# A change to a kernel

A Trainium2 kernel in Tile for eight cores. Each change is traced through the code before it is run; then its result is given, and at the end why.

## The reference

~~~python
import numpy as np
import jax
import jax.numpy as jnp
def _softmax(x, axis=-1):
    return jax.nn.softmax(x, axis=axis)
def _gelu(x):
    return jax.nn.gelu(x, approximate=True)
def _silu(x):
    return jax.nn.silu(x)
def _sigmoid(x):
    return jax.nn.sigmoid(x)
def _layernorm(x, axis=-1, eps=1e-05):
    m = jnp.mean(x, axis=axis, keepdims=True)
    v = jnp.var(x, axis=axis, keepdims=True)
    return (x - m) / jnp.sqrt(v + eps)
def _scatter_add(tgt, idx, src, axis=0):
    return tgt.at[idx].add(src)
def _segment_sum(src, seg, n):
    return jax.ops.segment_sum(src, seg, n)
kernel_name = 'mk_seq_preln_d1_jaxref_r4_85e362'
def setup_float32(seed: int=0):
    np.random.seed(seed)
    _w = jnp.asarray
    def _L0_attn_setup():
        import jax, jax.numpy as jnp
        import numpy as np
        B, S, D, H = (2, 512, 256, 16)
        HD = D // H
        key = jax.random.key(0)
        ks = jax.random.split(key, 5)
        return {'x': jax.random.normal(ks[0], (B, S, D), dtype=jnp.float32), 'qkv_w': jax.random.normal(ks[1], (3 * D, D), dtype=jnp.float32) * (1.0 / np.sqrt(D)), 'qkv_b': jax.random.normal(ks[2], (3 * D,), dtype=jnp.float32) * 0.02, 'proj_w': jax.random.normal(ks[3], (D, D), dtype=jnp.float32) * (1.0 / np.sqrt(D)), 'proj_b': jax.random.normal(ks[4], (D,), dtype=jnp.float32) * 0.02}
    _L0_attn_in = _L0_attn_setup()
    def _L0_ffn_setup():
        import jax, jax.numpy as jnp
        import numpy as np
        FP8_MAX = 448.0
        key = jax.random.key(0)
        k_x, k_w, k_b = jax.random.split(key, 3)
        B, S, IN, OUT = (4, 2048, 256, 256)
        x = jax.random.normal(k_x, (B, S, IN), dtype=jnp.float32)
        w_fp32 = jax.random.normal(k_w, (OUT, IN), dtype=jnp.float32)
        weight_fp8 = w_fp32.astype(jnp.float8_e4m3fn).astype(jnp.float32)
        bias = jax.random.normal(k_b, (OUT,), dtype=jnp.float32)
        input_scale = jnp.ones((1,), dtype=jnp.float32)
        weight_scale = jnp.ones((1,), dtype=jnp.float32)
        return {'x': x, 'weight_fp8': weight_fp8, 'bias': bias, 'input_scale': input_scale, 'weight_scale': weight_scale}
    _L0_ffn_in = _L0_ffn_setup()
    _d = {'L0_attn_x': _L0_attn_in['x'], 'L0_attn_qkv_w': _L0_attn_in['qkv_w'], 'L0_attn_qkv_b': _L0_attn_in['qkv_b'], 'L0_attn_proj_w': _L0_attn_in['proj_w'], 'L0_attn_proj_b': _L0_attn_in['proj_b'], 'L0_ffn_weight_fp8': _L0_ffn_in['weight_fp8'], 'L0_ffn_bias': _L0_ffn_in['bias'], 'L0_ffn_input_scale': _L0_ffn_in['input_scale'], 'L0_ffn_weight_scale': _L0_ffn_in['weight_scale']}
    _x0 = _d['L0_attn_x']
    _d['L0_attn_x'] = jax.random.normal(jax.random.fold_in(jax.random.key(0), 1), (16, 512, 256), dtype=_x0.dtype)
    del _x0
    return _d
def reference_float32(L0_attn_x, L0_attn_qkv_w, L0_attn_qkv_b, L0_attn_proj_w, L0_attn_proj_b, L0_ffn_weight_fp8, L0_ffn_bias, L0_ffn_input_scale, L0_ffn_weight_scale):
    def _L0_attn_ref(x, qkv_w, qkv_b, proj_w, proj_b):
        import jax, jax.numpy as jnp
        import numpy as np
        B, S, D, H = (2, 512, 256, 16)
        HD = D // H
        b, s, d = x.shape
        qkv = jnp.einsum('bsd,ed->bse', x, qkv_w) + qkv_b
        qkv = qkv.reshape(b, s, 3, H, HD)
        q = jnp.transpose(qkv[:, :, 0], (0, 2, 1, 3))
        k = jnp.transpose(qkv[:, :, 1], (0, 2, 1, 3))
        v = jnp.transpose(qkv[:, :, 2], (0, 2, 1, 3))
        scale = 1.0 / jnp.sqrt(jnp.asarray(HD, dtype=x.dtype))
        scores = jnp.einsum('bhqe,bhke->bhqk', q, k) * scale
        attn = jax.nn.softmax(scores, axis=-1)
        out = jnp.einsum('bhqk,bhke->bhqe', attn, v)
        out = jnp.transpose(out, (0, 2, 1, 3)).reshape(b, s, d)
        out = jnp.einsum('bsd,ed->bse', out, proj_w) + proj_b
        return out
    def _L0_ffn_ref(x, weight_fp8, bias, input_scale, weight_scale):
        import jax, jax.numpy as jnp
        import numpy as np
        FP8_MAX = 448.0
        x_q = jnp.clip(x / input_scale, -FP8_MAX, FP8_MAX)
        x_dq = x_q.astype(jnp.float8_e4m3fn).astype(x.dtype) * input_scale
        w_dq = weight_fp8 * weight_scale
        out = jnp.einsum('bsi,oi->bso', x_dq, w_dq) + bias
        return out
    x = L0_attn_x
    x = x + _L0_attn_ref(_layernorm(x, axis=-1), L0_attn_qkv_w, L0_attn_qkv_b, L0_attn_proj_w, L0_attn_proj_b)
    x = x + _L0_ffn_ref(_layernorm(x, axis=-1), L0_ffn_weight_fp8, L0_ffn_bias, L0_ffn_input_scale, L0_ffn_weight_scale)
    return x
_drawn_inputs = setup_float32
def setup_float32(seed=0):
    import zlib
    import numpy as np
    out = dict(_drawn_inputs(seed))
    spreads = {}
    factors = {}
    for name, (base, spread) in spreads.items():
        noise = np.random.default_rng([zlib.crc32(name.encode()), seed]).standard_normal(out[name].shape)
        drawn = base * np.exp(spread * noise) if base else spread * noise
        out[name] = jnp.asarray(drawn.astype(out[name].dtype))
    for name, factor in factors.items():
        out[name] = (out[name] * factor).astype(out[name].dtype)
    return out
def setup_inputs():
    return {k: jnp.asarray(v).astype(jnp.bfloat16) for k, v in setup_float32(0).items()}
def reference(**inputs):
    out = reference_float32(**{k: v.astype(jnp.float32) for k, v in inputs.items()})
    return jax.tree.map(lambda v: v.astype(jnp.bfloat16), out)
~~~

## The kernel

This version passes the check below.

~~~python
from contextlib import ExitStack
import numpy as np
import concourse.bass as bass
from concourse import mybir
from concourse.masks import make_identity
F32 = mybir.dt.float32
I32 = mybir.dt.int32
BF16 = mybir.dt.bfloat16
ALU = mybir.AluOpType
ACTF = mybir.ActivationFunctionType
P = 128
S = 512
D = 256
H = 16
NB = 2
NT = S // P
GROUPS = [list(range(8))]
CHUNKS = [(0, 0, 2), (0, 2, 2), (1, 0, 2), (1, 2, 1), (1, 3, 1)]
def input_shard_spec():
    return {"L0_attn_x": (("core_a", "core_b", "hbm"), None, None)}
def kernel(tc, ins, outs):
    nc = tc.nc
    eng = mybir.EngineType
    with ExitStack() as es:
        const = es.enter_context(tc.sbuf_pool(name="const", bufs=1))
        every = [const.tile([P, 8, nq * D], BF16, name=f"every{c}") for c, (_, _, nq) in enumerate(CHUNKS)]
        cc = es.enter_context(
            tc.collective(replica_groups=GROUPS, shared_outs=[e[:] for e in every], sems=len(CHUNKS) + 1)
        )
        es.enter_context(tc.manual_schedule(engines={eng.PE, eng.Activation, eng.DVE, eng.Pool}))
        body(tc, nc, es, const, ins, outs[0], every, cc)
def body(tc, nc, es, const, ins, out, every, cc):
    work = es.enter_context(tc.sbuf_pool(name="work", bufs=2))
    small = es.enter_context(tc.sbuf_pool(name="small", bufs=4))
    ptp = es.enter_context(tc.sbuf_pool(name="ptp", bufs=8))
    psS = es.enter_context(tc.psum_pool(name="psS", bufs=3))
    psO = es.enter_context(tc.psum_pool(name="psO", bufs=1))
    psM = es.enter_context(tc.psum_pool(name="psM", bufs=1))
    x_d = ins["L0_attn_x"]
    bt = const.tile([P, P], BF16, name="bt")
    wqT = const.tile([P, 2, 4, 4, 32], BF16, name="wqT")
    nc.gpsimd.memset(wqT[:, 0, 0, 0, 0:2], 0.0)
    zeros = const.tile([P, S], BF16, name="zeros")
    nc.gpsimd.memset(zeros[:, 0:2], 0.0)
    nc.vector.memset(zeros[:], 0.0)
    nc.vector.memset(wqT[:], 0.0)
    nc.gpsimd.memset(bt[:], 0.0)
    x_sb = [const.tile([P, NT, D], BF16, name=f"x{b}") for b in range(NB)]
    wqkv = const.tile([P, 6, D], BF16, name="wqkv")
    wp = const.tile([P, 2, D], BF16, name="wp")
    wf = const.tile([P, 2, D], BF16, name="wf")
    w_d = ins["L0_attn_qkv_w"].rearrange("(c p) d -> p c d", p=P)
    xr = [x_d[b].rearrange("(p t) d -> p t d", p=P) for b in range(NB)]
    qb = ins["L0_attn_qkv_b"]
    nc.sync.dma_start(out=x_sb[0][:, 0:2, :], in_=xr[0][:, 0:2, :])
    nc.scalar.dma_start(out=wqkv[:, 0:4:2, :], in_=w_d[:, 0:4:2, :])
    nc.sync.dma_start(out=wqkv[:, 1:4:2, :], in_=w_d[:, 1:4:2, :])
    nc.sync.dma_start(out=x_sb[0][:, 2:4, :], in_=xr[0][:, 2:4, :])
    nc.sync.dma_start(out=wqkv[:, 4:6, :], in_=w_d[:, 4:6, :])
    for par in range(2):
        nc.sync.dma_start(
            out=bt[par:4:2, :].rearrange("G (i e) -> G i e", i=4)[:, :, 16 * par : 16 * par + 16],
            in_=qb[0:D].rearrange("(G i q e) -> q G i e", G=2, i=4, q=2)[par],
        )
    nc.sync.dma_start(out=bt[32:36, :], in_=qb[D : 3 * D].rearrange("(k p) -> k p", p=P))
    nc.sync.dma_start(out=wp[:], in_=ins["L0_attn_proj_w"].rearrange("(c p) d -> p c d", p=P))
    nc.sync.dma_start(out=wf[:], in_=ins["L0_ffn_weight_fp8"].rearrange("(c p) d -> p c d", p=P))
    pb_row = const.tile([1, 2, D], BF16, name="pb_row")
    nc.sync.dma_start(out=pb_row[:, 0, :], in_=ins["L0_attn_proj_b"].rearrange("(o d) -> o d", o=1))
    nc.sync.dma_start(out=pb_row[:, 1, :], in_=ins["L0_ffn_bias"].rearrange("(o d) -> o d", o=1))
    sc_in = const.tile([P, 2], BF16, name="sc_in")
    for i, n in enumerate(("L0_ffn_input_scale", "L0_ffn_weight_scale")):
        nc.sync.dma_start(out=sc_in[:, i : i + 1], in_=ins[n].rearrange("(o d) -> o d", o=1).to_broadcast([P, 1]))
    nc.sync.dma_start(out=x_sb[1][:], in_=xr[1])
    ident = const.tile([P, P], BF16, name="ident")
    make_identity(nc, ident[:])
    nhalf = const.tile([P, 8], F32, name="nhalf")
    nc.gpsimd.memset(nhalf[:], -0.5)
    ones = const.tile([P, P], BF16, name="ones")
    nc.gpsimd.memset(ones[:], 1.0)
    vaug = [const.tile([P, NT, H, 32], BF16, name=f"vaug{b}") for b in range(NB)]
    wkT = const.tile([P, 2, D], BF16, name="wkT")
    wvT = const.tile([P, 2, D], BF16, name="wvT")
    wpT = const.tile([P, 2, D], BF16, name="wpT")
    wfT = const.tile([P, 2, D], BF16, name="wfT")
    qT = [const.tile([P, 4, S], BF16, name=f"qT{b}") for b in range(NB)]
    kT = [const.tile([P, 2, S], BF16, name=f"kT{b}") for b in range(NB)]
    xn = [const.tile([P, NT, D], BF16, name=f"xn{b}") for b in range(NB)]
    xnT = [const.tile([P, 2, S], BF16, name=f"xnT{b}") for b in range(NB)]
    xb = [const.tile([P, NT, D], F32, name=f"xb{b}") for b in range(NB)]
    A = [const.tile([P, NT, D], BF16, name=f"A{b}") for b in range(NB)]
    R = const.tile([P, NB, NT, 4, 4], F32, name="R")
    bqk = const.tile([P, 36], F32, name="bqk")
    bv = const.tile([P, 2], BF16, name="bv")
    bias_bc = const.tile([P, 2, D], F32, name="bias_bc")
    cs = const.tile([P, 1], F32, name="cs")
    rin = const.tile([P, 1], F32, name="rin")
    cs_abs = const.tile([P, 1], F32, name="cs_abs")
    is2 = const.tile([P, 2], F32, name="is2")
    def ps(pool, tag, shape, dt=F32):
        return pool.tile(shape, dt, name=tag, tag=tag)
    def norm_stats(srcs, mv):
        sts = [small.tile([P, 6], F32, name="st") for _ in srcs]
        for st, s in zip(sts, srcs):
            nc.vector.bn_stats(out=st[:], in_=s)
        for i, st in enumerate(sts):
            nc.vector.bn_aggr(out=mv[:, i, :], in_=st[:])
    def rstd(mv, rs, n):
        nc.gpsimd.tensor_scalar(out=rs, in0=mv[:, :, 1], scalar1=1.0, scalar2=1e-5, op0=ALU.mult, op1=ALU.add)
        nc.gpsimd.tensor_tensor(out=rs, in0=rs, in1=nhalf[:, :n], op=ALU.pow)
    mv0 = [const.tile([P, 2, 2], F32, name=f"mv0_{i}") for i in range(4)]
    rs0 = [const.tile([P, 2], F32, name=f"rs0_{i}") for i in range(4)]
    def ln_stats(b, hf):
        i = 2 * b + hf
        norm_stats([x_sb[b][:, 2 * hf + u, :] for u in range(2)], mv0[i])
        rstd(mv0[i], rs0[i][:], 2)
    def ln_norm(b, hf):
        i = 2 * b + hf
        for u in range(2):
            nc.vector.tensor_scalar(
                out=xn[b][:, 2 * hf + u, :], in0=x_sb[b][:, 2 * hf + u, :], scalar1=mv0[i][:, u, 0:1],
                scalar2=rs0[i][:, u : u + 1], op0=ALU.subtract, op1=ALU.mult,
            )
    def ln_norm_pool(b, hf):
        i = 2 * b + hf
        nm = const.tile([P, 2], F32, name=f"nm{i}")
        nc.gpsimd.tensor_tensor(out=nm[:], in0=mv0[i][:, :, 0], in1=rs0[i][:], op=ALU.mult)
        nc.gpsimd.tensor_scalar(out=nm[:], in0=nm[:], scalar1=-1.0, scalar2=0.0, op0=ALU.mult, op1=ALU.add)
        for u in range(2):
            nc.gpsimd.tensor_scalar(
                out=xn[b][:, 2 * hf + u, :], in0=x_sb[b][:, 2 * hf + u, :], scalar1=rs0[i][:, u : u + 1],
                scalar2=nm[:, u : u + 1], op0=ALU.mult, op1=ALU.add,
            )
    def ln_T(b, ts, pool, tag):
        pt = ps(pool, tag, [P, 2, len(ts) * P], BF16)
        for u, t in enumerate(ts):
            for k in range(2):
                nc.tensor.transpose(pt[:, k, u * P : (u + 1) * P], xn[b][:, t, k * P : (k + 1) * P], ident[:])
        nc.vector.tensor_copy(xnT[b][:, :, ts[0] * P : (ts[-1] + 1) * P], pt[:])
    def proj_mm(dst, b, w, c0, n):
        kind, g = w
        for k in range(2):
            lhsT = wqT[:, k, g].rearrange("p i e -> p (i e)") if kind == "q" else wkT[:, k, g * P : (g + 1) * P]
            nc.tensor.matmul(
                dst, lhsT=lhsT, rhs=xnT[b][:, k, c0 : c0 + n], start=(k == 0), stop=(k == 1), skip_group_check=True
            )
    def proj_dst(b, w, c0, n):
        kind, g = w
        return (qT if kind == "q" else kT)[b][:, g, c0 : c0 + n], (bqk[:, g : g + 1] if kind == "q" else bqk[:, 32 + g : 33 + g])
    def qk(b, items):
        pq = ps(psM, "m", [P, S])
        o = 0
        for w, c0, n in items:
            proj_mm(pq[:, o : o + n], b, w, c0, n)
            o += n
        (k0, g0), c0, n = items[0]
        if len(items) == 2 and items[1][0] == (k0, g0 + 1) and k0 == "q":
            nc.vector.tensor_tensor(
                out=qT[b][:, g0 : g0 + 2, c0 : c0 + n], in0=pq[:].rearrange("p (g n) -> p g n", g=2),
                in1=bqk[:, g0 : g0 + 2].unsqueeze(2).to_broadcast([P, 2, n]), op=ALU.add,
            )
            return
        o = 0
        for w, c0, n in items:
            dst, bias = proj_dst(b, w, c0, n)
            nc.vector.tensor_scalar_add(dst, pq[:, o : o + n], bias)
            o += n
    def vproj(b, hf):
        vproj_evac(b, hf, vproj_mm(b, hf, psM, "m"))
    def vproj_mm(b, hf, pool, tag):
        pv = ps(pool, tag, [P, 2, D])
        for u in range(2):
            for k in range(2):
                t = 2 * hf + u
                nc.tensor.matmul(
                    pv[:, u, :], lhsT=xnT[b][:, k, t * P : (t + 1) * P], rhs=wvT[:, k, :], start=(k == 0),
                    stop=(k == 1), skip_group_check=True,
                )
        return pv
    def vproj_evac(b, hf, pv):
        nc.vector.tensor_copy(
            vaug[b][:, 2 * hf : 2 * hf + 2, :, 0:16], pv[:].rearrange("p t (h i) -> p t h i", i=16)
        )
    def w_T(pt, w, cs_):
        for k in range(2):
            for i, c in enumerate(cs_):
                nc.tensor.transpose(pt[:, k, i, :], w[:, c, k * P : (k + 1) * P], ident[:])
    def wpf_T():
        pt = ps(psM, "m", [P, 2, 2, 2, P], BF16)
        w_T(pt[:, 0], wp, (0, 1))
        w_T(pt[:, 1], wf, (0, 1))
        for i, wT in enumerate((wpT, wfT)):
            nc.vector.tensor_copy(wT[:].rearrange("p k e -> p (k e)"), pt[:, i].rearrange("p k c e -> p (k c e)"))
    rows = const.tile([1, 2, D], BF16, name="rows")
    rhi = const.tile([1, D], F32, name="rhi")
    def bias_rows():
        pv = ps(psM, "m", [1, D])
        for k in range(2):
            nc.tensor.matmul(pv[:], lhsT=bv[:, k : k + 1], rhs=wpT[:, k, :], start=(k == 0), stop=(k == 1))
        nc.vector.tensor_add(rhi[:], pv[:], pb_row[:, 0, :])
        nc.vector.tensor_copy(rows[:, 0, :], rhi[:])
        nc.vector.tensor_sub(rows[:, 1, :], rhi[:], rows[:, 0, :])
        sin32 = const.tile([P, 1], F32, name="sin32")
        nc.vector.tensor_copy(sin32[:], sc_in[:, 0:1])
        nc.vector.tensor_mul(cs[:], sc_in[:, 0:1], sc_in[:, 1:2])
        nc.vector.reciprocal(rin[:], sin32[:])
        isneg = const.tile([P, 1], F32, name="isneg")
        nc.vector.tensor_scalar(out=isneg[:], in0=sin32[:], scalar1=0.0, scalar2=-2.0, op0=ALU.is_lt, op1=ALU.mult)
        nc.vector.tensor_scalar_add(isneg[:], isneg[:], 1.0)
        nc.vector.tensor_mul(cs_abs[:], cs[:], isneg[:])
        nc.vector.tensor_mul(is2[:, 0:1], sin32[:], sin32[:])
        nc.vector.tensor_scalar_mul(is2[:, 1:2], is2[:, 0:1], 1e-5)
    def bias_all():
        pb = ps(psM, "m", [P, 2, D])
        for i, (lo, hi) in enumerate(((rows[:, 0, :], rows[:, 1, :]), (pb_row[:, 1, :], None))):
            nc.tensor.matmul(pb[:, i, :], lhsT=ones[0:1, :], rhs=lo, start=True, stop=hi is None, skip_group_check=True)
            if hi is not None:
                nc.tensor.matmul(pb[:, i, :], lhsT=ones[0:1, :], rhs=hi, start=False, stop=True, skip_group_check=True)
        nc.vector.tensor_copy(bias_bc[:], pb[:])
        add_bias(0)
    def add_bias(b):
        nc.gpsimd.tensor_tensor(
            out=xb[b][:], in0=x_sb[b][:], in1=bias_bc[:, 0:1, :].to_broadcast([P, NT, D]), op=ALU.add
        )
    rounds = []
    for c, (b, q0, nq) in enumerate(CHUNKS):
        kn = 4 // nq
        for g in range(4):
            for k0 in range(0, NT, kn):
                rounds.append((c, b, q0, nq, g, list(range(k0, k0 + kn))))
    NR = len(rounds)
    s_tiles, p_tiles = {}, {}
    o_tile = [None]
    warm_cols = {r: (256, 256) for r in (19, 20, 22, 24, 25, 26, 27, 28, 29, 30)}
    def scores(r):
        c, b, q0, nq, g, kts = rounds[r]
        ts = [ps(psS, "s", [P, 2, len(kts), nq * P]) for _ in range(2)]
        s_tiles[r] = ts
        for ki, kt in enumerate(kts):
            for j in range(4):
                nc.tensor.matmul(
                    ts[j // 2][:, j % 2, ki, :], lhsT=kT[b][32 * j : 32 * j + 32, g // 2, kt * P : (kt + 1) * P],
                    rhs=qT[b][32 * j : 32 * j + 32, g, q0 * P : (q0 + nq) * P], start=True, stop=True,
                    skip_group_check=True,
                )
    def exps(r):
        p_tiles[r] = []
        for t in s_tiles.pop(r):
            pT = ptp.tile(list(t.shape), BF16, name="pT", tag="pT")
            nc.scalar.activation(pT[:], t[:], ACTF.Exp, scale=0.25)
            p_tiles[r].append(pT)
    def pv(r):
        c, b, q0, nq, g, kts = rounds[r]
        ng = 4 if nq == 1 else 1
        if kts[0] == 0 and g % ng == 0:
            o = ps(psO, "o", [P, nq, ng, 4, 32])
            o_tile[0] = o
            nc.tensor.matmul(
                o[:].rearrange("p a g b c -> p (a g b c)"), lhsT=zeros[:, 0:P], rhs=zeros[:, 0 : nq * ng * P],
                start=True, stop=False, skip_group_check=True,
            )
        o = o_tile[0]
        for n in warm_cols.get(r, ()):
            nc.tensor.matmul(
                o[:].rearrange("p a g b c -> p (a g b c)")[:, 0:n], lhsT=zeros[:, 0:P], rhs=zeros[:, 0:n],
                start=False, stop=False, skip_group_check=True,
            )
        pts = p_tiles.pop(r)
        for j in range(4):
            for ki, kt in enumerate(kts):
                for q in range(nq):
                    nc.tensor.matmul(
                        o[:, q, g % ng, j, :], lhsT=pts[j // 2][:, j % 2, ki, q * P : (q + 1) * P],
                        rhs=vaug[b][:, kt, 8 * (g // 2) + 2 * j + g % 2, :], start=False, stop=(kt == NT - 1),
                        skip_group_check=True,
                    )
        if kts[-1] != NT - 1 or g % ng != ng - 1:
            return
        if ng == 1:
            rr = R[:, b, q0 : q0 + nq, g, :]
            nc.vector.reciprocal(rr, o[:, :, 0, :, 16])
            nc.vector.tensor_tensor(
                out=A[b][:, q0 : q0 + nq, P * (g // 2) : P * (g // 2) + P].rearrange(
                    "p t (j s i) -> p t j s i", s=2, i=16
                )[:, :, :, g % 2, :],
                in0=o[:, :, 0, :, 0:16], in1=rr.unsqueeze(3).to_broadcast([P, nq, 4, 16]), op=ALU.mult,
            )
        else:
            rr = R[:, b, q0, :, :]
            nc.vector.reciprocal(rr, o[:, 0, :, :, 16])
            for G in range(2):
                nc.vector.tensor_tensor(
                    out=A[b][:, q0, P * G : P * G + P].rearrange("p (j s i) -> p s j i", s=2, i=16),
                    in0=o[:, 0, 2 * G : 2 * G + 2, :, 0:16],
                    in1=rr[:, 2 * G : 2 * G + 2, :].unsqueeze(3).to_broadcast([P, 2, 4, 16]), op=ALU.mult,
                )
    def send(c, res, parts):
        b, q0, nq = CHUNKS[c]
        dst = out.rearrange("(r b) (p t) d -> b p r t d", b=NB, p=P)[b][:, :, q0 : q0 + nq, :]
        dst = dst.rearrange("p r t d -> p r (t d)")
        sems = [cc.sems[c + i] for i in range(len(parts))]
        for (p0, p1), sem in zip(parts, sems):
            inc = cc.remote_dma_broadcast_einops(
                every[c][p0:p1], res[p0:p1], remote_sem=sem, repeat="R p f -> S p R f"
            )
            cc.wait_inc(sem, inc, acquire=[every[c][p0:p1]])
        for p0, p1 in parts:
            nc.sync.dma_start(out=dst[p0:p1], in_=every[c][p0:p1])
    def post(c):
        b, q0, nq = CHUNKS[c]
        n = nq * P
        aT = work.tile([P, 2, n], BF16, name=f"aT{nq}")
        x1 = work.tile([P, nq, D], F32, name=f"x1{nq}")
        x1b = work.tile([P, nq, D], F32, name=f"x1b{nq}")
        y = work.tile([P, nq, D], F32, name=f"y{nq}")
        cc_ = work.tile([P, nq, D], F32, name=f"c{nq}")
        xq = work.tile([P, nq, D], BF16, name=f"xq{nq}")
        xqT = work.tile([P, 2, n], BF16, name=f"xqT{nq}")
        res = const.tile([P, nq, D], BF16, name=f"res{c}")
        def transposes(src, t0):
            pt = ps(psM, "m", [P, 2, n], BF16)
            for u in range(nq):
                for k in range(2):
                    nc.tensor.transpose(pt[:, k, u * P : (u + 1) * P], src[:, t0 + u, k * P : (k + 1) * P], ident[:])
            return pt
        def linear(lT, wT):
            pp = ps(psM, "m", [P, nq, D])
            for u in range(nq):
                for k in range(2):
                    nc.tensor.matmul(
                        pp[:, u, :], lhsT=lT[:, k, u * P : (u + 1) * P], rhs=wT[:, k, :], start=(k == 0),
                        stop=(k == 1), skip_group_check=True,
                    )
            return pp
        def s1():
            pt = transposes(A[b], q0)
            nc.vector.tensor_copy(aT[:], pt[:])
        mv = small.tile([P, nq, 2], F32, name=f"mv{nq}")
        rs = small.tile([P, nq], F32, name=f"rs{nq}")
        rs2 = small.tile([P, nq], F32, name=f"rsb{nq}")
        def s2():
            pp = linear(aT, wpT)
            nc.vector.tensor_add(x1[:], pp[:], xb[b][:, q0 : q0 + nq, :])
        def s2b():
            norm_stats([x1[:, u, :] for u in range(nq)], mv)
            rstd(mv, rs[:], nq)
            nc.gpsimd.tensor_tensor(out=rs2[:], in0=rs[:], in1=rin[:].to_broadcast([P, nq]), op=ALU.mult)
        def s3():
            for u in range(nq):
                nc.vector.tensor_scalar(
                    out=y[:, u, :], in0=x1[:, u, :], scalar1=mv[:, u, 0:1], scalar2=rs2[:, u : u + 1],
                    op0=ALU.subtract, op1=ALU.mult,
                )
        def s3b():
            nc.vector.tensor_scalar(
                out=cc_[:].bitcast(I32), in0=y[:].bitcast(I32), scalar1=0x7F800000, scalar2=0x00400000,
                op0=ALU.bitwise_and, op1=ALU.bitwise_or,
            )
            nc.vector.tensor_scalar(
                out=cc_[:], in0=cc_[:], scalar1=1.5 * 2.0**-6, scalar2=2.0**20, op0=ALU.max, op1=ALU.mult
            )
        def s4():
            for u in range(nq):
                e = nc.gpsimd if u == 1 else nc.vector
                e.tensor_tensor(out=y[:, u, :], in0=y[:, u, :], in1=cc_[:, u, :], op=ALU.add)
                e.tensor_tensor(out=xq[:, u, :], in0=y[:, u, :], in1=cc_[:, u, :], op=ALU.subtract)
        def s4b():
            nc.gpsimd.tensor_tensor(
                out=x1b[:], in0=x1[:], in1=bias_bc[:, 1:2, :].to_broadcast([P, nq, D]), op=ALU.add
            )
        def s5():
            pt = transposes(xq, 0)
            nc.vector.tensor_scalar(out=xqT[:], in0=pt[:], scalar1=448.0, scalar2=-448.0, op0=ALU.min, op1=ALU.max)
        def s6():
            pp = linear(xqT, wfT)
            nc.vector.scalar_tensor_tensor(
                out=res[:], in0=pp[:], scalar=cs[:], in1=x1b[:], op0=ALU.mult, op1=ALU.add
            )
            send(c, res[:].rearrange("p t d -> p (t d)"), [(0, P)])
        return [s1, s2, s2b, s3, s3b, s4, s4b, s5, s6]
    def post_last(c, between):
        b, q0, nq = CHUNKS[c]
        aT = work.tile([P, 2, P], BF16, name="aTl")
        x1 = const.tile([P, D], F32, name="x1l")
        x1b = const.tile([P, D], F32, name="x1bl")
        y = const.tile([P, D], F32, name="yl")
        c1 = const.tile([P, D], F32, name="cl")
        xq = const.tile([P, D], BF16, name="xql")
        xqT = const.tile([P, 2, P], BF16, name="xqTl")
        res = const.tile([P, D], BF16, name="resl")
        mv = small.tile([P, 1, 2], F32, name="mvl")
        sd = small.tile([P, 1], F32, name="sdl")
        pp = ps(psS, "s", [P, D])
        def residual():
            nc.tensor.matmul(pp[:], lhsT=ident[:], rhs=x_sb[b][:, q0, :], start=True, stop=False, skip_group_check=True)
            for i in range(2):
                nc.tensor.matmul(
                    pp[:], lhsT=ones[0:1, :], rhs=rows[:, i, :], start=False, stop=False, skip_group_check=True
                )
        def rest():
            for k in range(2):
                pt = ps(psS, "s", [P, P], BF16) if k == 0 else ps(psM, "m", [P, P], BF16)
                nc.tensor.transpose(pt[:], A[b][:, q0, k * P : (k + 1) * P], ident[:])
                if k == 0:
                    nc.scalar.copy(aT[:, k, :], pt[:])
                else:
                    nc.vector.tensor_copy(aT[:, k, :], pt[:])
            for k in range(2):
                nc.tensor.matmul(
                    pp[:], lhsT=aT[:, k, :], rhs=wpT[:, k, :], start=False, stop=(k == 1), skip_group_check=True
                )
            norm_stats([pp[:]], mv)
            nc.scalar.copy(x1[:], pp[:])
            nc.scalar.activation(sd[:], mv[:, 0, 1:2], ACTF.Sqrt, bias=is2[:, 1:2], scale=is2[:, 0:1])
            nc.gpsimd.tensor_tensor(out=x1b[:], in0=x1[:], in1=bias_bc[:, 1, :], op=ALU.add)
            between()
            nc.vector.reciprocal(sd[:], sd[:])
            hs = [slice(0, P), slice(P, D)]
            for h in hs:
                nc.vector.tensor_scalar(
                    out=y[:, h], in0=x1[:, h], scalar1=mv[:, 0, 0:1], scalar2=sd[:], op0=ALU.subtract, op1=ALU.mult
                )
            for h in hs:
                nc.vector.tensor_scalar(
                    out=c1[:, h].bitcast(I32), in0=y[:, h].bitcast(I32), scalar1=0x7F800000, scalar2=0x00400000,
                    op0=ALU.bitwise_and, op1=ALU.bitwise_or,
                )
            for h in hs:
                nc.vector.tensor_scalar(
                    out=c1[:, h], in0=c1[:, h], scalar1=1.5 * 2.0**-6, scalar2=2.0**20, op0=ALU.max, op1=ALU.mult
                )
            for h in hs:
                nc.vector.tensor_add(y[:, h], y[:, h], c1[:, h])
            for h in hs:
                nc.vector.tensor_sub(xq[:, h], y[:, h], c1[:, h])
            for k, h in enumerate(hs):
                pt = ps(psS, "s", [P, P], BF16) if k == 0 else ps(psM, "m", [P, P], BF16)
                nc.tensor.transpose(pt[:], xq[:, h], ident[:])
                nc.vector.tensor_scalar(
                    out=xqT[:, k, :], in0=pt[:], scalar1=448.0, scalar2=-448.0, op0=ALU.min, op1=ALU.max
                )
            pf = ps(psS, "s", [P, D])
            for k in range(2):
                nc.tensor.matmul(
                    pf[:], lhsT=xqT[:, k, :], rhs=wfT[:, k, :], start=(k == 0), stop=(k == 1), skip_group_check=True
                )
            nc.vector.scalar_tensor_tensor(
                out=res[:], in0=pf[:], scalar=cs_abs[:], in1=x1b[:], op0=ALU.mult, op1=ALU.add
            )
            send(c, res[:], [(0, 64), (64, P)])
        return residual, rest
    def warm(n):
        w = ps(psO, "o", [P, S])
        for _ in range(n):
            nc.tensor.matmul(w[:], lhsT=zeros[:, 0:P], rhs=zeros[:], start=True, stop=True, skip_group_check=True)
    warm(3)
    for G in range(2):
        pt = ps(psS, "s", [P, 2, 2, P], BF16)
        w_T(pt, wqkv, (G, 2 + G))
        for par in range(2):
            nc.scalar.copy(
                wqT[:, :, 2 * G + par, :, 16 * par : 16 * par + 16],
                pt[:, :, 0, :].rearrange("p k (i s e) -> p k i s e", i=4, s=2)[:, :, :, par, :],
            )
        nc.scalar.copy(wkT[:, :, G * P : (G + 1) * P], pt[:, :, 1, :])
    ln_stats(0, 0)
    ln_stats(0, 1)
    for b in range(NB):
        nc.gpsimd.memset(vaug[b][:], 1.0)
    ln_norm(0, 0)
    pt = ps(psS, "s", [P, 2, 2, P], BF16)
    warm(1)
    w_T(pt, wqkv, (4, 5))
    warm(1)
    nc.scalar.copy(wvT[:].rearrange("p k e -> p (k e)"), pt[:].rearrange("p k c e -> p (k c e)"))
    pbt = ps(psO, "o", [P, 36], BF16)
    nc.tensor.transpose(pbt[:], bt[0:36, :], ident[0:36, 0:36])
    nc.scalar.copy(bqk[:], pbt[:])
    nc.scalar.copy(bv[:], pbt[:, 34:36])
    ln_T(0, (0, 1), psM, "m")
    ln_norm(0, 1)
    pk = ps(psS, "s", [P, S])
    pq = ps(psS, "s", [P, S])
    proj_mm(pk[:, 0:D], 0, ("k", 0), 0, D)
    proj_mm(pq[:, 0:D], 0, ("q", 0), 0, D)
    dst, bias = proj_dst(0, ("k", 0), 0, D)
    nc.scalar.activation(dst, pk[:, 0:D], ACTF.Identity, bias=bias)
    dst, bias = proj_dst(0, ("q", 0), 0, D)
    nc.vector.tensor_scalar_add(dst, pq[:, 0:D], bias)
    ln_T(0, (2, 3), psM, "m")
    pv01 = vproj_mm(0, 0, psO, "o")
    vproj_evac(0, 0, pv01)
    scores(0)
    def f(fn, *args):
        return lambda: fn(*args)
    q, k = (lambda g: ("q", g)), (lambda g: ("k", g))
    fill = {r: [] for r in range(NR + 40)}
    tail = {r: [] for r in range(NR + 40)}
    pre = {0: [f(qk, 0, [(k(0), D, D), (q(1), 0, D)])]}
    fill[0] += [f(qk, 0, [(k(1), 0, S)])]
    tail[0] += [f(warm, 1)]
    fill[1] += [f(vproj, 0, 1)]
    fill[2] += [f(qk, 0, [(q(2), 0, D), (q(3), 0, D)])]
    fill[3] += [f(qk, 0, [(q(0), D, D), (q(1), D, D)])]
    fill[4] += [f(qk, 0, [(q(2), D, D), (q(3), D, D)])]
    fill[5] += [wpf_T]
    fill[6] += [bias_rows]
    fill[7] += [bias_all]
    tail[3] += [f(ln_stats, 1, 0)]
    tail[4] += [f(ln_norm_pool, 1, 0)]
    tail[5] += [f(ln_stats, 1, 1)]
    tail[6] += [f(ln_norm_pool, 1, 1)]
    tail[8] += [f(ln_T, 1, (0, 1, 2, 3), psM, "m")]
    fill[11] += [f(qk, 1, [(k(0), 0, S)])]
    fill[12] += [f(qk, 1, [(q(0), 0, D), (q(1), 0, D)])]
    fill[13] += [f(vproj, 1, 0)]
    fill[14] += [f(qk, 1, [(k(1), 0, S)])]
    fill[15] += [f(qk, 1, [(q(2), 0, D), (q(3), 0, D)])]
    tail[17] += [f(add_bias, 1)]
    fill[18] += [f(vproj, 1, 1)]
    fill[22] += [f(qk, 1, [(q(0), D, D), (q(1), D, D)])]
    fill[24] += [f(qk, 1, [(q(2), D, D), (q(3), D, D)])]
    def place(c, spots):
        for (lst, r), fn in reversed(list(zip(spots, post(c)))):
            lst[r].insert(0, fn)
    F, T = fill, tail
    place(0, [(F, 9), (F, 10), (T, 10), (T, 12), (T, 13), (T, 14), (T, 14), (F, 16), (F, 17)])
    place(1, [(T, 16), (T, 18), (T, 18), (T, 20), (T, 21), (T, 22), (T, 22), (T, 23), (F, 26)])
    place(2, [(T, 24), (F, 25), (T, 25), (T, 26), (T, 27), (T, 27), (T, 29), (F, 28), (F, 30)])
    place(3, [(T, 28), (F, 29), (T, 29), (T, 30), (T, 30), (T, 30), (T, 30), (T, 31), (T, 32)])
    for r in range(NR):
        exps(r)
        for fn in pre.get(r, []):
            fn()
        if r + 1 < NR:
            scores(r + 1)
        for fn in fill[r]:
            fn()
        if r > 0:
            pv(r - 1)
        for fn in tail[r]:
            fn()
    residual, rest = post_last(len(CHUNKS) - 1, lambda: [fn() for fn in fill[NR] + tail[NR]])
    residual()
    pv(NR - 1)
    rest()
~~~

## The check

Each version is built for the chip and then run in the instruction-level simulator with its race detector on. The run must end, and the outputs must be finite and agree with the reference within bounds. A version can fail by a data race, a semaphore race, a deadlock, NaN or inf, wrong values, a read of memory that it has not written, or a refusal by the build. The simulator fills memory that was never written with NaN and refuses most reads of bytes that still belong to an earlier tile. Tile gives a tile its slot at its first write; tiles of one tag take their slots in the order in which the code first writes them, while other ready work may be reordered; a deadlock over slots is found when the kernel is built.

## Change 1, to the kernel above

~~~diff
--- before.py
+++ after.py
@@ -15,7 +15,7 @@
 NB = 2
 NT = S // P
 GROUPS = [list(range(8))]
-CHUNKS = [(0, 0, 2), (0, 2, 2), (1, 0, 2), (1, 2, 1), (1, 3, 1)]
+CHUNKS = [(0, 0, 2), (0, 2, 2), (1, 0, 1), (1, 1, 1), (1, 2, 1), (1, 3, 1)]
 def input_shard_spec():
     return {"L0_attn_x": (("core_a", "core_b", "hbm"), None, None)}
 def kernel(tc, ins, outs):
@@ -231,7 +231,7 @@
     NR = len(rounds)
     s_tiles, p_tiles = {}, {}
     o_tile = [None]
-    warm_cols = {r: (256, 256) for r in (19, 20, 22, 24, 25, 26, 27, 28, 29, 30)}
+    warm_cols = {r: (256, 256) for r in range(19, 31)}
     def scores(r):
         c, b, q0, nq, g, kts = rounds[r]
         ts = [ps(psS, "s", [P, 2, len(kts), nq * P]) for _ in range(2)]
@@ -525,9 +525,10 @@
             lst[r].insert(0, fn)
     F, T = fill, tail
     place(0, [(F, 9), (F, 10), (T, 10), (T, 12), (T, 13), (T, 14), (T, 14), (F, 16), (F, 17)])
-    place(1, [(T, 16), (T, 18), (T, 18), (T, 20), (T, 21), (T, 22), (T, 22), (T, 23), (F, 26)])
-    place(2, [(T, 24), (F, 25), (T, 25), (T, 26), (T, 27), (T, 27), (T, 29), (F, 28), (F, 30)])
-    place(3, [(T, 28), (F, 29), (T, 29), (T, 30), (T, 30), (T, 30), (T, 30), (T, 31), (T, 32)])
+    place(1, [(T, 16), (T, 18), (T, 18), (T, 20), (T, 20), (T, 21), (T, 21), (T, 22), (F, 23)])
+    place(2, [(T, 20), (F, 21), (T, 21), (T, 22), (T, 22), (T, 22), (T, 22), (T, 23), (T, 25)])
+    place(3, [(T, 24), (F, 25), (T, 25), (T, 26), (T, 26), (T, 26), (T, 26), (F, 27), (F, 28)])
+    place(4, [(T, 28), (F, 29), (T, 29), (T, 30), (T, 30), (T, 30), (T, 30), (T, 32), (T, 32)])
     for r in range(NR):
         exps(r)
         for fn in pre.get(r, []):
@@ -540,6 +541,8 @@
             pv(r - 1)
         for fn in tail[r]:
             fn()
+    root = const.tile([P, 1], F32, name="root")
+    nc.scalar.activation(root[:], is2[:, 0:1], ACTF.Sqrt)
     residual, rest = post_last(len(CHUNKS) - 1, lambda: [fn() for fn in fill[NR] + tail[NR]])
     residual()
     pv(NR - 1)
~~~

### Trace

1. Hunks in order.
 - `CHUNKS`: batch 1's first chunk (1,0,2) becomes (1,0,1) and (1,1,1). Touches `every`, the sems count, rounds, the nq=1 work tags, `res{c}`.
 - `warm_cols`: keys become 19..30 without gaps. Touches the psO bank.
 - `place`: chunks 1 to 3 get new spots, and chunk 4 gets a line. Touches psM tag "m" and the work and small tags.
 - `root`: a [P,1] const tile and one Sqrt activation on `is2[:, 0:1]` after the loop.

2. Rounds. Chunks 0 and 1 have nq=2, so `kn = 4 // nq` = 2 and 4×2 = 8 rounds each: 0–7 and 8–15. Each nq=1 chunk has kn = 4, so 4 rounds: chunk 2 is 16–19, chunk 3 is 20–23, chunk 4 is 24–27, chunk 5 is 28–31. NR is still 32. The old chunk 2 was 16–23 with kts [0,1] then [2,3] per g; the new round 16 has g=0, kts [0,1,2,3], and round 17 has g=1.

3. Scores: are qT and kT ready? `scores(r+1)` runs in iteration r, before `fill[r]`. scores(16), in iteration 15, needs k(0) over all S (fill 11) and q(0) in columns 0–127 (fill 12). scores(17), in iteration 16, needs q(1), fill 12. scores(18), in iteration 17, has g=2: k(1) is fill 14 and q(2) is fill 15. Chunk 3 uses columns 128–255, still inside the first D. scores(24), in iteration 23, needs q(0) columns 256–383, fill 22; scores(25) needs q(1), fill 22; scores(26), in iteration 25, needs q(2), fill 24. All are written earlier.

4. Is vaug ready for pv? `pv(r - 1)` runs in iteration r, after `fill[r]`. It reads `vaug[b][:, kt, ...]` for every kt in kts. For batch 1 the writers are `fill[13] += [f(vproj, 1, 0)]` (t = 0, 1) and `fill[18] += [f(vproj, 1, 1)]` (t = 2, 3); the diff moves neither.
 - pv(16) runs in iteration 17 with kts [0,1,2,3], so it reads vaug[1] at t = 2 and 3 before iteration 18 issues the projection.
 - In the old list, round 16 had kts [0,1], and kts [2,3] first came in pv(17), iteration 18, just after fill[18].
 - pv(17), in iteration 18, comes after fill[18] and is good.

5. What does pv(16) read there? `nc.gpsimd.memset(vaug[b][:], 1.0)` ran for both batches before the loop, so the bytes are written, finite and belong to this tile. That excludes NaN and an unwritten read. Could Tile delay pv(16) until the projection? Dependencies follow traced order: the matmuls come first, then the vproj_evac copy as a write after read. Tile supplies those semaphores, so the order is fixed and no race follows. The old value is read on every schedule.

6. Size of the damage. Round 16 is g=0: `8 * (g // 2) + 2 * j + g % 2` gives heads 0, 2, 4, 6. Column 16 is meant to be 1, so the denominator is right. For the 256 keys of t = 2, 3, V is replaced by 1.0 in 16 columns. About half of the softmax weight falls there, so those 64 columns of A[1][:,0] are near 0.5 where a 512-key mean of unit-scale V is small. The projection has weights of spread 1/16: the error in x1 is about 0.5·√64/16 = 0.25 per element, against x near 1. The layer norm passes this on, and the ffn weights have spread 1 over 256 inputs, so outputs of spread near 16 are off by about 4 in the t=0 rows of batch 1, one eighth of the result. That is far above bf16 rounding.

7. psO over the new chunks. With nq=1, ng=4 and `o` is [P,1,4,4,32] = 512 fp32, one bank. It opens at g=0 with a start=True zero matmul over 512 columns and ends at g=3. Warm matmuls with start=False add zeros on columns 0–255, whose bits are set by the opener. Rounds 21 and 23, new in the dict, fall inside an open group of chunk 3. Nothing wrong arises here. psS tiles are 2·4·128 fp32 = 4 KiB, as 2·2·256 was; 3×2+1+1 = 8 banks.

8. Placements. Chunk 2's A completes in pv(19), iteration 20, and s1 is T20 after it; chunk 3: pv(23), T24; chunk 4: pv(27), T28. Chunk 1: s5 T22, s6 F23. Chunk 2: s2 F21, s2b T21, s3 to s4b T22, s5 T23, s6 T25. Chunk 3: s4 and s4b T26, s5 F27, s6 F28. Chunk 4: s5 and s6 in T32, run by `between()`; the reversed `insert(0)` keeps s5 first. `add_bias(1)` in T17 precedes s2 in F21.

9. Slots. Three chunks now share the nq=1 work tags with bufs=2. Chunk 4's aT1 is first written in T28, and chunk 2's was last read in F21; its x1b in T30 follows chunk 2's last read in T25. Tags mv1, rs1 and rsb1 have three users on four slots. Each "m" tile is evacuated in the function that fills it, so no cycle over slots appears.

10. Semaphores and space. `len(CHUNKS) + 1` = 7; chunks 0–4 use sems 0–4, and the last uses 5 and 6. `every` totals 8+8+4·4 = 32 KiB per partition, as before; `res` sums are equal too.

11. `root`: is2 is written by `bias_rows` in fill 6, both are in SBUF as fp32, and the function takes ScalarE. No exps follow, so only the table set changes ahead of the tail's Sqrt.

12. Weighing. The slots, semaphores, space and operands hold. The one fault is step 4: pv(16) takes ones in place of V for half the keys of four heads, deterministically and finitely. The run should end, and the comparison should then reject one eighth of the rows.

Verdict before the run: it gives wrong values (chance of passing: 3 in 100).

### Result

The version gave wrong values.

~~~text
AssertionError: relative error 9.394180e-02 > 2e-2
assert 0.09394179684752342 < 0.02
~~~

## Trying a fix

Step 4 of the trace found this fault: `pv(16)` reads `vaug[1]` before `fill[18]` projects it. The finite relative error 9.394180e-02 against 2e-2 fits step 6's damage. The projection must be issued by `fill[17]`, which precedes `pv(16)`; only this deadline moved ahead of its writer.

~~~diff
--- before.py
+++ after.py
@@ -518,5 +518,5 @@
     fill[15] += [f(qk, 1, [(q(2), 0, D), (q(3), 0, D)])]
     tail[17] += [f(add_bias, 1)]
-    fill[18] += [f(vproj, 1, 1)]
+    fill[17] += [f(vproj, 1, 1)]
     fill[22] += [f(qk, 1, [(q(0), D, D), (q(1), D, D)])]
     fill[24] += [f(qk, 1, [(q(2), D, D), (q(3), D, D)])]
~~~

`vproj(1, 1)` now writes t = 2 and 3 before `pv(16)`, and `xnT[1]` is complete from `tail[8]`. In `fill[17]` it follows chunk 0's s6, which evacuates its "m" tile first, so no slot cycle arises. PSUM, SBUF and semaphore counts stay the same. The other stages of chunks 2 to 4 still follow their inputs, so a hidden second fault is unlikely. Chance of passing: 94 in 100.

The patched version passed the check.

The run confirms that with `vproj(1, 1)` in `fill[17]` the outputs agree within bounds. It tested the chunk split, the warm matmuls, the new placements and `root` only together; the patched version was not run on a chip. The patch cures the fault and keeps the whole change. The projection is issued one iteration earlier, after chunk 0's last stage in `fill[17]`.

## Why change 1 failed

The rule is Tile's: dependencies follow the order in which the code issues reads and writes, so a projection issued after its reader is ordered behind it and cannot supply it. In the kernel before the change round 16 had kts [0,1]; t=2 and 3 first came in pv(17), just after `fill[18]`. A chip would execute the same early read and be harmed; not run.

The trace in hindsight. The forecast was right. Step 4 decided it: pv(16) "reads `vaug[1]` at t = 2 and 3 before iteration 18 issues the projection". Steps 5 and 6 rightly gave a finite, ordered stale value on one eighth of the rows. Step 6's error of about 4 against 16 is 0.25 there; over one eighth of the rows, if the measure is root-mean-square, it gives about 0.09, close to what the message reports. The recounts of rounds, placements, semaphores (7) and banks (8) agree with the code. The patched version keeps the chunk split, the warm matmuls, `root` and every placement of the change, so its pass bears out steps 7 to 11 together for the check.

To carry over. When a change to chunk sizes alters which key tiles a round takes, list for each round every tile it reads and confirm that its producer is issued earlier; a buffer pre-filled with a constant turns a late producer into silent wrong values.
